# A change to a kernel

A Trainium2 kernel in raw Bass. Each change is traced through the code before it is run; then its result is given, and at the end why.

## The inputs

From the reference program:

~~~python
kernel_name = 'mk_early_fusion_embed_d2_tok_img256_r4_675be0'
~~~

The reference program's inputs, by name, type and shape:

~~~text
x: float32 [4, 64, 64, 64]
x_txt: int32 [4, 32]
L0_tok_conv1_w: float32 [16, 64]
L0_tok_conv1_b: float32 [16]
L0_tok_bn_gamma: float32 [16]
L0_tok_bn_beta: float32 [16]
L0_tok_bn_mean: float32 [16]
L0_tok_bn_var: float32 [16]
L0_tok_conv2_w: float32 [9, 16]
L0_tok_conv2_b: float32 [9]
L0_txt_A_w: float32 [8000, 64]
L0_txt_C_w: float32 [8000, 64]
L0_txt_U_w: float32 [8000, 64]
L0_txt_ln_g: float32 [64]
L0_txt_ln_b: float32 [64]
L0_txt_W: float32 [64, 64]
L0_txt_b: float32 [64]
L0_attn_gamma: float32 [64]
L0_attn_beta: float32 [64]
L0_attn_Wq: float32 [64, 256]
L0_attn_Wk: float32 [64, 256]
L0_attn_Wv: float32 [64, 256]
L0_attn_Wg: float32 [64, 256]
L0_attn_bg: float32 [256]
L0_attn_Wo: float32 [256, 64]
L0_attn_bo: float32 [64]
L0_ffn_router_w: float32 [8, 64]
L0_ffn_w1: float32 [8, 64, 64]
L0_ffn_b1: float32 [8, 64]
L0_ffn_w2: float32 [8, 64, 64]
L0_ffn_b2: float32 [8, 64]
L1_attn_W_Q: float32 [64, 64]
L1_attn_W_K: float32 [64, 64]
L1_attn_W_V: float32 [64, 64]
L1_ffn_Wg: float32 [64, 8]
L1_ffn_bg: float32 [8]
L1_ffn_bias: float32 [8]
L1_ffn_W1: float32 [8, 64, 128]
L1_ffn_b1: float32 [8, 128]
L1_ffn_W2: float32 [8, 128, 64]
L1_ffn_b2: float32 [8, 64]
~~~

## The kernel

This version passes the check below. Parts that the changes do not touch are left out, as marked.

~~~python
from contextlib import ExitStack
import numpy as np
import concourse.bass as bass
from concourse import mybir
F32 = mybir.dt.float32
F32R = mybir.dt.float32r
I32 = mybir.dt.int32
U32 = mybir.dt.uint32
ALU = mybir.AluOpType
ACT = mybir.ActivationFunctionType
X = mybir.AxisListType.X
P = 128
B, C, HH, WW = 4, 64, 64, 64
D = 64
TXT = 32
L = C * HH + TXT
NT = (L + P - 1) // P
TG = 3
NG = NT // TG
GT = TG * B
GW = GT * D
SETS = 3
EPS = 1e-5
HEADS, HC = 8, 32
E = 8
GAMMA = 0.96875
LAG = 3
TW = TG * P
CK, KK = 16, 9
WQ = 1024
CP = C // 2
RING = 5
# ... lines 33 to 44 stand in the diff
    with ExitStack() as ctx:
        top = ctx
        def sb(name, shape, dt=F32, where=None):
            return (where or ctx).enter_context(nc.sbuf_tensor(name, shape, dt))
        def sem(name):
            return ctx.enter_context(nc.semaphore(name))
        hid = sb("hid", [P, B, NT, D])
        ident = sb("ident", [P, P])
        ones = sb("ones", [P, P])
        causal = sb("causal", [P, P])
        desc = sb("desc", [P, E])
# ... lines 56 to 62 stand in the diff
        ln_mean = sb("ln_mean", [P, 2, GT])
        ln_var = sb("ln_var", [P, 2, GT])
        ln_ve = sb("ln_ve", [P, 2, GT])
        ln_rs = sb("ln_rs", [P, 2, GT])
        lnbuf = sb("lnbuf", [P, 3, 2, GW])
        cen, sq, zz = lnbuf[:, 0], lnbuf[:, 1], lnbuf[:, 2]
        sems = {}
        def S(name):
            if name not in sems:
                sems[name] = sem(name)
            return sems[name]
# ... lines 74 to 106 left out
        gw1 = sb("gw1", [P, E * P], F32)
        gw1x = sb("gw1x", [P, E * P], F32)
# ... lines 109 to 113 left out
        pickH = sb("pickH", [P, 2, 2, E], F32)
        pick = sb("pick", [P, 2, E], F32)
        pickM = sb("pickM", [P, 2 * E * D], F32R)
        NQ = 5 * D
# ... lines 118 to 134 stand in the diff
            prodX = sb("prodX", [P, 8, 256], F32, attn)
            part = sb("part", [P, 64], F32, attn)
            at = sb("at", [P, P], F32, attn)
            at2 = sb("at2", [P, P], F32, attn)
# ... lines 139 to 148 stand in the diff
            zt = sb("zt", [P, 2, GT * P], F32R, deep)
            lg = sb("lg", [P, 12, GT * E], F32, deep)
            rt = sb("rt", [P, 8, GT], F32, deep)
            comb = sb("comb", [P, GT * E], F32, deep)
            pickZ = sb("pickZ", [P, 2 * E * P], F32R, deep)
# ... lines 154 to 173 left out
        ps = ctx.enter_context(nc.psum_tensor("ps", [P, 8, 512], F32))
        block = ctx.enter_context(nc.Block())
        A = a
        def gram_pe(pe):
            pe.wait_ge(S("txt_put"), 16 * B)
            def back(g, par):
                z = zs1[:, par].rearrange("p (t b d) -> p t b d", b=B, t=TG)
                pe.wait_ge(S("z1_ready"), g + 1)
                if late(g, 2):
                    pe.wait_ge(S("zt_split"), g - 1)
                for pair in range(2):
                    for t in range(TG):
                        mm = pe.transpose(ps[:, 2 + 2 * par + pair, P * t:P * t + P], z[:, t, 2 * pair:2 * pair + 2, :].rearrange("p b d -> p (b d)"), ident[:, :])
                mm.then_inc(S("z1_turned"), 1)
                for t in range(TG):
                    rows_ = TXT if isinstance(g, int) and g == NG - 1 and t == TG - 1 else P
                    for m in range(2):
                        first = isinstance(g, int) and g == 0 and t == 0
                        last = isinstance(g, int) and g == NG - 1 and t == TG - 1
                        mm = pe.matmul(ps[:, m, 0:256], z[0:rows_, t, 2 * m:2 * m + 2, :].rearrange("p b d -> p (b d)"), z[0:rows_, t, :, :],
                                       start=first, stop=last, skip_group_check=True)
                mm.then_inc(S("gram_mm"), 1)
            steps(pe, lambda g, par, ahead, far: back(g, par))
            pe.wait_ge(S("gram_out"), 1)
            pe.wait_ge(S("attw_in"), 16 * 10)
            for m in range(2):
                for t in range(B):
                    h = 64 * (t % 2)
# ... lines 202 to 249 stand in the diff
        def ln_stats_parts(v, ph, g, par):
            link = chain(v, ph + "ln_v", g, 3)
            link(v.tensor_reduce(three(ln_sum[:, par]), grp(g), X, ALU.add))
            yield
            link(v.tensor_scalar(ln_mean[:, par], ln_sum[:, par], 1.0 / D, None, ALU.mult))
            v.tensor_tensor(four(cen[:, par]), grp(g), bc(three(ln_mean[:, par]), D), ALU.subtract).then_inc(S(ph + "cen_ready"), 1)
# ... lines 256 to 263 left out
        def next_norms_v(v, ph):
            for g in (0, 1):
                ln_stats(v, ph, g, g)
                yield
                ln_var_v(v, ph, g, g, 1.0 / D, EPS)
                yield
# ... lines 270 to 287 stand in the diff
            v.tensor_tensor(zst[:, par, :, 1, :], zz[:, par].rearrange("p (j d) -> p j d", d=D), zst[:, par, :, 0, :].bitcast(F32),
                            ALU.subtract).then_inc(S(ph + "zl_ready"), 1)
        def chain(eng, name, g, per, start=0):
            k = [start]
            def link(ins):
                k[0] += 1
                ins.then_inc(S(name), 1)
                eng.wait_ge(S(name), g * per + k[0])
            return link
        def ln_scalar(s, ph, g, par):
            s.wait_ge(S(ph + "cen_ready"), g + 1)
            s.activation(sq[:, par], cen[:, par], ACT.Square).then_inc(S(ph + "sq_ready"), 1)
# ... lines 300 to 302 left out
        def moe_sum_v(v, ph, g, par):
            link = chain(v, ph + "sum_v", g, 1)
            link(v.tensor_reduce(three(ln_sum[:, par]), grp(g), X, ALU.add))
            v.tensor_scalar(ln_mean[:, par], ln_sum[:, par], 1.0 / D, None, ALU.mult).then_inc(S(ph + "mean_ready"), 1)
        def moe_var_v(v, ph, g, par):
            v.wait_ge(S(ph + "sq_ready"), g + 1)
            link = chain(v, ph + "var_v", g, 1)
            link(v.tensor_reduce(three(ln_var[:, par]), four(sq[:, par]), X, ALU.add))
            v.tensor_scalar(ln_ve[:, par], ln_var[:, par], 1.0 / D, EPS, ALU.mult, ALU.add).then_inc(S(ph + "ve_ready"), 1)
        def moe_center_p(p, ph, g, par):
            p.wait_ge(S(ph + "mean_ready"), g + 1)
            p.tensor_tensor(four(cen[:, par]), grp(g), bc(three(ln_mean[:, par]), D), ALU.subtract).then_inc(S(ph + "cen_ready"), 1)
# ... lines 315 to 333 stand in the diff
        def logits(pe, ph, g, par):
            pe.wait_ge(S(ph + "zt_ready"), 2 * g + 2)
            for c in range(2):
                for t in range(TG):
                    dst = ps[:, 7, 0:GT * E].rearrange("p (t h c e) -> p t c h e", t=TG, h=2, c=2)[:, t, c]
# ... lines 339 to 363 left out
        def mix1_pe(pe):
# ... lines 365 to 388 left out
            def step(g, par, ahead, far):
                for u in range(U):
# ... lines 391 to 412 left out
                            pe.wait_ge(S("mlg_used"), ahead + 1)
                        turn_back(pe, "m", g - 1, 0)
                    if u == 5 and late(g, 1):
                        pe.wait_ge(S("mh_added"), 2 * g - 1)
                        turn_back(pe, "m", g - 1, 1)
            first_pe(pe, "m")
            pe.wait_ge(S("attn_free"), 1)
            steps(pe, step)
            for u in range(U - LAG, U):
                outputs(NG - 1, 0, u)
            pe.wait_ge(S("mh_added"), 2 * NG - 2)
            turn_back(pe, "m", NG - 1, 0)
            pe.wait_ge(S("mh_added"), 2 * NG - 1)
            turn_back(pe, "m", NG - 1, 1)
        def mix2_pe(pe):
# ... lines 428 to 450 left out
            def step(g, par, ahead, far):
# ... lines 452 to 502 left out
        def ret_pe(pe):
# ... lines 504 to 511 left out
            def project(g, par, t):
                k = TG * g + t
                pe.wait_ge(S("rzt_ready"), SETS * g + SETS)
                if late(g, 1) or t >= 1:
                    pe.wait_ge(S("rope_read"), k)
                    pe.wait_ge(S("val_ready"), k)
                for b in range(B):
                    zb = zt[:, par, P * (TG * b + t):P * (TG * b + t) + P]
                    for dst, c in ((ps[:, b // 2, 256 * (b % 2):256 * (b % 2) + 256], slice(0, 4 * D)), (ps[:, 2, D * b:D * b + D], slice(4 * D, NQ))):
                        for n, w in enumerate((wqkH, wqkL)):
                            mm = pe.matmul(dst, zb, w[:, c], start=(n == 0), stop=(n == 1), skip_group_check=True)
                mm.then_inc(S("qkv_mm"), 1)
# ... lines 524 to 532 left out
            def scores(g, t):
# ... lines 534 to 537 left out
                for b in (0, 2, 1, 3):
                    h = slice(64 * (b % 2), 64 * (b % 2) + 64)
                    mm = pe.matmul(ps[:, 5 + b % 2, P * (b // 2):P * (b // 2) + P], qkT[h, t, 2 * (b // 2) + 1, :], qkT[h, t, 2 * (b // 2), :], start=True, stop=True,
                                   skip_group_check=True)
                mm.then_inc(S("score_mm"), 1)
            def outputs(k, t):
                pe.wait_ge(S("state_ready"), k + 1)
                pe.wait_ge(S("pmat_ready"), k + 1)
                for b in range(B):
                    pe.matmul(ps[:, 3, D * b:D * b + D], qkT[:, t, 2 * (b // 2), :], state[:, t, b, :], start=True, stop=False,
                              skip_group_check=True)
                    mm = pe.matmul(ps[:, 3, D * b:D * b + D], pmat[:, t, b, :], val[:, t, b, :], start=False, stop=True,
                                   skip_group_check=True)
# ... lines 551 to 558 left out
            def step(g, par, ahead, far):
# ... lines 560 to 580 left out
            project(0, 0, 0)
            turn_qk(0, 0)
            project(0, 0, 1)
            steps(pe, step)
            outputs(TG * NG - 1, TG - 1)
# ... lines 586 to 595 stand in the diff
                if ahead is not None:
                    if late(g, 1):
                        v.wait_ge(S("z1_ready"), g)
                    ln_norm(v, "a", ahead, 1 - par)
                if far is not None:
                    ln_stats(v, "a", far, par)
                if far is not None:
                    var(far, par)
                low(g, par)
# ... lines 605 to 609 left out
            steps(v, step)
            v.wait_ge(S("gram_mm"), NG)
# ... lines 612 to 619 stand in the diff
                                     wq2[:, :].unsqueeze(1).unsqueeze(1).to_broadcast([P, 2, 2, 256]), ALU.mult))
            v.tensor_reduce(part[:, :], prodX[:, :, :].rearrange("p m (h c) -> p (m h) c", c=HC), X, ALU.add).then_inc(S("part_ready"), 1)
            v.wait_ge(S("att_ready"), 1)
            SC = 1.0 / np.sqrt(HC) / np.sqrt(L)
            a4 = at[:, :].rearrange("p (s t h) -> p s t h", s=B, t=B)
            b4 = at2[:, :].rearrange("p (s t h) -> p s t h", s=B, t=B)
            m3 = atm[:, :].rearrange("p (s h) -> p s h", s=B)
            link(v.tensor_scalar(at[:, :].rearrange("p (q r x) -> p r q x", q=2, r=2), ps[:, 2:4, 0:64].rearrange("p r (q x) -> p r q x", q=2), float(SC), None, ALU.mult))
            link(v.tensor_reduce(m3, a4.rearrange("p s t h -> p s h t"), X, ALU.max))
            v.tensor_tensor(a4, a4, m3.unsqueeze(2).to_broadcast([P, B, B, HEADS]), ALU.subtract).then_inc(S("att_sub"), 1)
# ... lines 630 to 670 stand in the diff
            for e in range(E):
                p.memset(desc[:, e:e + 1], float(E - e))
            spots = ident[:, :].rearrange("p (h c y) -> p h c y", h=2, c=2)
            for h in range(2):
                ins = p.tensor_tensor(pickH[:, h], spots[:, h, :, 0:E], spots[:, h, :, E:2 * E], ALU.add)
# ... lines 676 to 690 left out
            for r in range(0, P, 32):
                ins = p.tensor_copy(bias2S[r:r + 16, :, :, :], bias2H[r:r + 16, :, :, :])
            link(ins)
            p.sem_inc(S("deep_ready"), 1)
        R = lambda n: lg[:, n, :].rearrange("p (j e) -> p j e", e=E)
        bce = lambda x: x.unsqueeze(2).to_broadcast([P, GT, E])
        row = lambda x: x.unsqueeze(1).to_broadcast([P, GT, E])
        def top_two(v, ph, g):
            link = chain(v, ph + "top_v", g, 11)
            v.wait_ge(S(ph + "lg_ready"), g + 1)
            src = ps[:, 7, 0:GT * E].rearrange("p (j e) -> p j e", e=E)
            if ph == "x":
                ins = v.tensor_tensor(R(0), src, row(lgb[:, 0:E]), ALU.add)
            else:
                ins = v.tensor_copy(R(0), src)
# ... lines 706 to 725 left out
        def weights(v, ph, g):
# ... lines 727 to 735 left out
            cs = combS[:, :, :].rearrange("p j (r x e) -> p j r x e", r=2, x=2)
# ... lines 737 to 741 left out
        def add_chunk(v, ph, g, c):
# ... lines 743 to 745 left out
            dst = grp(g).rearrange("p (h c) t d -> p c h t d", c=2)[:, c]
            v.tensor_tensor(dst, dst, ps[:, 7, 0:TW].rearrange("p (t h d) -> p h t d", t=TG, h=2), ALU.add).then_inc(S(ph + "h_added"), 1)
        def mix1_v(v):
            U = 8
            def weigh(g, u):
                v.wait_ge(S("mh_act"), U * g + u + 1)
                v.wait_ge(S("mc_mm"), U * g + u + 1)
                if late(g, 1) or u >= 4:
                    v.wait_ge(S("my_mm"), U * g + u - 3)
                v.tensor_tensor(hc[:, u % 4], hact[:, u % 4], ps[:, 4:6, 0:TW], ALU.mult).then_inc(S("mhc_ready"), 1)
            def step(g, par, ahead, far):
                top = top_two(v, "m", ahead) if ahead is not None else None
# ... lines 758 to 770 stand in the diff
                        next(wgt)
                    if u == 5 and late(g, 1):
                        add_chunk(v, "m", g - 1, 1)
                    if u == 0 and ahead is None:
                        v.wait_ge(S("mh_added"), 4)
                        v.wait_ge(S("mhz_added"), NG)
# ... lines 777 to 789 left out
        def mix2_v(v):
            U = 16
            def scale(g, par, u):
# ... lines 793 to 796 left out
            def step(g, par, ahead, far):
# ... lines 798 to 829 left out
        def ret_v(v):
# ... lines 831 to 846 left out
            def add(k):
                dst = hid[:, :, bass.ds(k, 1) if not isinstance(k, int) else slice(k, k + 1), :].rearrange("p b t d -> p b (t d)")
                v.tensor_tensor(dst, dst, ps[:, 3, 0:256].rearrange("p (b d) -> p b d", b=B), ALU.add).then_inc(S("ret_added"), 1)
            def update(g, t):
# ... lines 851 to 854 left out
                for h in range(2):
# ... lines 856 to 858 left out
                    ins = v.tensor_tensor(stt[r, :, :], own, kv, ALU.add)
                ins.then_inc(S("stt_v"), 1)
                v.wait_ge(S("stt_v"), k + 1)
                for h in range(2):
                    r = slice(64 * h, 64 * h + 64)
                    new = state[r, (t + 1) % TG, :, :].rearrange("p (j r) d -> p r j d", r=2)[:, h]
                    ins = v.tensor_scalar(new, stt[r, :, :], float(GAMMA ** P), None, ALU.mult)
# ... lines 866 to 868 left out
            def step(g, par, ahead, far):
# ... lines 870 to 888 left out
            v.wait_ge(S("mh_added"), 2 * NG)
            v.memset(state[:, :, :, :], 0.0).then_inc(S("state_zero"), 1)
            rope(0, 0, 0)
            steps(v, step)
            v.wait_ge(S("ret_mm"), NT)
# ... lines 894 to 902 stand in the diff
                high(g, par)
# ... lines 904 to 925 stand in the diff
                s.wait_ge(S(ph + "tp_ready"), SETS * (g - 1))
            s.activation(zst[:, par, :, 0, :], zz[:, par].rearrange("p (j d) -> p j d", d=D), ACT.Copy).then_inc(S(ph + "zh_ready"), 1)
        def evac_s(s, ph, g, par, banks):
            for q in range(SETS):
                s.wait_ge(S(ph + "tp_ready"), SETS * g + q + 1)
                s.activation(zt[:, par, 512 * q:512 * q + 512], ps[:, banks[q % len(banks)], :], ACT.Copy).then_inc(S(ph + "zt_ready"), 1)
# ... lines 932 to 950 left out
        def mix1_s(s):
# ... lines 952 to 954 left out
            def act(g, u):
# ... lines 956 to 960 left out
                s.activation(hact[:, u % 4], ps[:, b:b + 2, 0:TW], ACT.Gelu, bias=fb1[:, e:e + 1]).then_inc(S("mh_act"), 1)
            def step(g, par, ahead, far):
                for u in range(U):
                    act(g, u)
                    if ahead is not None and u in (0, 1):
# ... lines 966 to 973 stand in the diff
                        evac_out(s, "m", U, g, 0)
                    if u == 7 and ahead is not None:
# ... lines 976 to 984 left out
        def mix2_s(s):
# ... lines 986 to 992 left out
            def step(g, par, ahead, far):
                for k in range(U // 2):
                    if k == 1 and ahead is not None:
                        evac_z(s, "x", ahead, 1 - par, 1)
                    if k == 3 and ahead is not None:
                        tanh_s(s, "x", ahead)
                    if k == 5 and ahead is not None:
                        evac_comb(s, "x", ahead, 1 - par)
                    act(g, 2 * k)
                    act(g, 2 * k + 1)
                    if k == 0 and ahead is not None:
                        evac_z(s, "x", ahead, 1 - par, 0)
                    if k == 0 and late(g, 1):
                        evac_out(s, "x", U, g - 1, 1)
                    if k == 2 and far is not None:
                        ln_scalar(s, "x", far, par)
                    if k == 4:
                        evac_out(s, "x", U, g, 0)
# ... lines 1011 to 1013 left out
        def ret_s(s):
# ... lines 1015 to 1017 left out
            def turned(g, t):
                s.wait_ge(S("qkT_mm"), TG * g + t + 1)
                s.activation(qkT[:, t, :, :], ps[:, 4, :].rearrange("p (n q) -> p n q", n=4), ACT.Copy).then_inc(S("qkT_ready"), 1)
            def step(g, par, ahead, far):
                for t in range(TG):
                    if t == 0 and late(g, 1) and ahead is not None:
                        split_s(s, "r", ahead, 1 - par)
                    if t == 1 and ahead is not None:
                        evac_s(s, "r", ahead, 1 - par, (7,))
                    if t < TG - 1 or ahead is not None:
                        turned(g if t < TG - 1 else ahead, (t + 1) % TG)
                    if t == 0:
                        values(g, 2)
                    elif ahead is not None:
                        values(ahead, t - 1)
                    if t == 1 and far is not None:
                        ln_scalar(s, "r", far, par)
                    if ahead is None and t < 2:
                        ln_scalar(s, "x", t, t)
            evac_s(s, "r", 0, 0, (7,))
            values(0, 0)
            turned(0, 0)
            values(0, 1)
# ... lines 1041 to 1048 stand in the diff
                p.wait_ge(S("az_ready"), g + 1)
                if late(g, 2):
                    p.wait_ge(S("gram_mm"), g - 1)
                z3 = zs1[:, par].rearrange("p (t b d) -> p b t d", b=B, t=TG)
                link(p.tensor_tensor(z3, four(zz[:, par]), row(gam), ALU.mult))
                p.tensor_tensor(z3, z3, row(bet), ALU.add).then_inc(S("z1_ready"), 1)
            def step(g, par, ahead, far):
                if ahead is not None:
                    affine(ahead, 1 - par)
                if far is not None:
                    ln_pool(p, "a", far, par)
            ln_pool(p, "a", 0, 0)
# ... lines 1061 to 1083 stand in the diff
                p.wait_ge(S("rope_read"), TG * g + t + 1)
                p.tensor_tensor(rot[:, t, :, :, :], rA[:, :, :, :], rB[:, :, :, :], ALU.add).then_inc(S("rot_ready"), 1)
            def step(g, par, ahead, far):
                for t in range(TG):
                    if t < TG - 1 or ahead is not None:
                        rope(g if t < TG - 1 else ahead, (t + 1) % TG)
                    if t == 2 and far is not None:
                        ln_pool(p, "r", far, par)
                    if ahead is None and t == 1:
                        p.wait_ge(S("rzl_ready"), NG)
                        for n in range(2):
                            moe_center_p(p, "x", n, n)
            z4 = pickZ[:, :].rearrange("p (x h d) -> p h x d", h=2, d=D)
            for h in range(2):
                ins = p.tensor_copy(z4[:, h], pickH[:, h].rearrange("p q e -> p (q e)").unsqueeze(2).to_broadcast([P, 2 * E, D]))
# ... lines 1099 to 1104 left out
        def _(sp):
# ... lines 1106 to 1120 left out
            for b in range(B):
                sp.dma_start(tx["u"][TXT * b:TXT * b + TXT, :], A["L0_txt_U_w"][0:TXT, :]).then_inc(S("txt_in"), 16)
            for dst, src in (("g", "L0_txt_ln_g"), ("b", "L0_txt_ln_b"), ("ob", "L0_txt_b")):
                sp.dma_start(tx[dst][:, :], A[src].partition_broadcast(P)).then_inc(S("txt_in"), 16)
            sp.dma_start(tx["wT"][:, :], A["txt_WT"]).then_inc(S("txt_in"), 16)
            rows_load(0)
            wdyn_load(0)
# ... lines 1128 to 1135 stand in the diff
                wdyn_load(b)
            sp.wait_ge(S("txt_done"), 1)
            for b in range(B):
                sp.dma_start(hid[0:TXT, b, NT - 1, :], tx["o"][TXT * b:TXT * b + TXT, :]).then_inc(S("txt_put"), 16)
            sp.wait_ge(S("txt_put"), 16 * B)
            sp.wait_ge(S("embed_done"), 1)
# ... lines 1142 to 1150 stand in the diff
            for h in range(2):
                r = slice(64 * h, 64 * h + 64)
                sp.dma_start(fw1[r, :].rearrange("p (e f) -> p e f", e=E), A["L0_ffn_w1"].rearrange("e d f -> d e f")).then_inc(n, 16)
                sp.dma_start(gw1[r, :].rearrange("p (e f) -> p e f", e=E), A["L1_ffn_W1"].rearrange("e d f -> d e f")).then_inc(S("gw1_in"), 16)
                sp.dma_start(wqk[r, :], A["w_qk"]).then_inc(n, 16)
            sp.dma_start(fb1[:, :], A["ffn0_b1T"]).then_inc(n, 16)
            sp.dma_start(b1row[:, :], A["L1_ffn_b1"].rearrange("e f -> (e f)").partition_broadcast(P)).then_inc(n, 16)
# ... lines 1158 to 1164 stand in the diff
                sp.dma_start(wrB[r, 1, E * h:E * h + E], A["L1_ffn_Wg"]).then_inc(n, 16)
            for lay, src in enumerate(("L0_ffn_b2", "L1_ffn_b2")):
                for h in range(2):
                    for c in range(2):
                        for i in range(4):
                            r = 64 * h + 32 * c + E * i
                            sp.dma_start(bias2[r:r + E, lay, c, D * h:D * h + D], A[src]).then_inc(n, 16)
            def tab_load(g, par):
                if late(g, 2):
                    sp.wait_ge(S("rope_read"), TG * (g - 1))
                sp.dma_start(tabc[:, par], A["tables"][g if isinstance(g, int) else bass.ds(g, 1)] if isinstance(g, int)
                             else A["tables"][bass.ds(g, 1)].rearrange("o p t c -> (o p) t c")).then_inc(S("tab_in%d" % par), 16)
# ... lines 1177 to 1186 stand in the diff
                for b in range(B):
                    sp.dma_start(out[b, t0 * P:t1 * P, :].rearrange("(t p) d -> p t d", p=P), hid[:, b, t0:t1, :]).then_inc(S("out_done"), 16)
            for b in range(B):
                sp.dma_start(out[b, (NT - 1) * P:L, :], hid[0:TXT, b, NT - 1, :]).then_inc(S("out_done"), 16)
            sp.wait_ge(S("out_done"), 16 * 4 * B)
        @block.tensor
        def _(pe):
# ... lines 1194 to 1196 left out
            def conv(pair):
                pe.wait_ge(S("xch_in"), 32 * (pair + 1))
                for r in range(2):
# ... lines 1200 to 1202 left out
                    for j in range(4):
                        n = 4 * r + j
                        mm = pe.matmul(ps[32 * j:32 * j + 32, CONV + r, :], w1c[:, :], (xch, xch2)[pair][:, 512 * n:512 * n + 512], start=True, stop=True,
                                       skip_group_check=True)
# ... lines 1207 to 1372 left out
        def _(p):
# ... lines 1374 to 1385 left out
            for n, k in (("a", "A"), ("c", "C")):
                p.indirect_dma_start(out=tx[n][:, :], out_offset=None, in_=A["L0_txt_%s_w" % k],
                                     in_offset=bass.IndirectOffsetOnAxis(ap=idc[:, 0:1], axis=0)).then_inc(S("gath_in"), 16)
            p.wait_ge(S("tx_v"), 14)
            p.tensor_tensor(tx["m"][:, 5:6], tx["m"][:, 4:5], nhalf[:, 0:1], ALU.pow).then_inc(S("root_ready"), 1)
# ... lines 1391 to 1396 stand in the diff
def rotary_tables():
    f = np.float32
    j = np.arange(0, D, 2, dtype=f)
    inv = (f(1.0) / f(10000.0) ** (j / f(D))).astype(f)
    pos = np.arange(NT * P, dtype=f)
# ... lines 1402 to 1404 left out
    scale = (base[None, :] ** (pos[:, None] / f(512.0))).astype(f)
# ... lines 1406 to 1458 left out
~~~

## The check

Each version is built for the chip and then run in the instruction-level simulator with its race detector on. The run must end, and the outputs must be finite and agree with the reference within bounds. A version can fail by a data race, a semaphore race, a deadlock, NaN or inf, wrong values, a read of memory that it has not written, or a refusal by the build. The simulator fills memory that was never written with NaN and refuses most reads of bytes that still belong to an earlier tile.

## Change 1, to the kernel above

~~~diff
--- before.py
+++ after.py
@@ -33,12 +33,8 @@
 TERMS = (((1, 0),), ((1, 1),), ((1, 2), (2, 0)), ((2, 1),), ((0, 0), (0, 1)), ((0, 2),), ((2, 2),))
 NTERM = len(TERMS)
 def steps(eng, step):
-    step(0, 0, 1, 2)
-    with eng.Fori(0, (NG - 3) // 2) as i:
-        for u in (0, 1):
-            step(2 * i + 1 + u, 1 - u, 2 * i + 2 + u, 2 * i + 3 + u)
-    step(NG - 2, 1, NG - 1, None)
-    step(NG - 1, 0, None, None)
+    for g in range(NG):
+        step(g, g % 2, g + 1 if g + 1 < NG else None, g + 2 if g + 2 < NG else None)
 def late(g, n):
     return not isinstance(g, int) or g >= n
 def build(nc, a, out, wd_dram):
@@ -56,7 +52,7 @@
         nhalf = sb("nhalf", [P, GT])
         gam = sb("gam", [P, D])
         bet = sb("bet", [P, D])
-        bo_row = sb("bo_row", [P, D])
+        bo_col = sb("bo_col", [P, 1])
         lgb = sb("lgb", [P, 2 * E])
         lgb2 = sb("lgb2", [P, E])
         ln_sum = sb("ln_sum", [P, 2, GT])
@@ -118,17 +114,20 @@
         wqk = sb("wqk", [P, NQ], F32)
         wqkH = sb("wqkH", [P, NQ], F32R)
         wqkL = sb("wqkL", [P, NQ], F32R)
+        turned = ExitStack()
+        with turned:
+            ztH = sb("ztH", [P, NG, 2, TW], F32R, turned)
+        mz = sb("mz", [P, NG, GW])
         attn = ExitStack()
         with attn:
             zs1 = sb("zs1", [P, 2, GW], F32, attn)
-            ztH = sb("ztH", [P, 2, NT * P], F32R, attn)
-            ztL = sb("ztL", [P, 2, NT * P], F32R, attn)
+            ztL = sb("ztL", [P, NG, 2, TW], F32R, attn)
             wk2 = sb("wk2", [P, 256], F32, attn)
             wq2 = sb("wq2", [P, 256], F32, attn)
             wv2 = sb("wv2", [P, 256], F32, attn)
-            wgp = sb("wgp", [P, 2, 256], F32, attn)
-            wgH = sb("wgH", [P, 2, 256], F32R, attn)
-            wgL = sb("wgL", [P, 2, 256], F32R, attn)
+            wg2 = sb("wg2", [P, 256], F32, attn)
+            wgH = sb("wgH", [P, 256], F32R, attn)
+            wgL = sb("wgL", [P, 256], F32R, attn)
             wo = sb("wo", [P, 2, D], F32, attn)
             bgc = sb("bgc", [P, 2], F32, attn)
             gramS = sb("gramS", [P, 2, 256], F32, attn)
@@ -139,10 +138,15 @@
             atm = sb("atm", [P, 4 * HEADS], F32, attn)
             wmH = sb("wmH", [P, B, 2, 256], F32R, attn)
             wmL = sb("wmL", [P, B, 2, 256], F32R, attn)
-            sig = sb("sig", [P, 2, TG * P], F32, attn)
+            attS = sb("attS", [P, 2 * B, HEADS], F32, attn)
+            sig = sb("sig", [P, 2, 2, TW], F32, attn)
+            yb = sb("yb", [P, 2, TW], F32, attn)
         wmix = prodX[:, :, :].rearrange("p (s r) c -> p s r c", s=B)
-        def gated(slot, mc, t0, n):
-            return zs1[:, slot, TG * P * mc + t0:TG * P * mc + t0 + n]
+        def og(k):
+            return zs1[:, k % 2].rearrange("p (h n) -> p h n", h=2)
+        NK = 4 * NG
+        def mzz(g):
+            return mz[:, g]
         deep = ExitStack()
         with deep:
             zst = sb("zst", [P, 2, GT, 2, D], F32R, deep)
@@ -202,48 +206,65 @@
                     mm = pe.matmul(ps[:, 4 + 2 * m + t % 2, 256 * (t // 2):256 * (t // 2) + 256], gramS[h:h + 64, t // 2, P * m:P * m + P],
                                    wk2[h:h + 64, :], start=True, stop=True, skip_group_check=True)
             mm.then_inc(S("x_ready"), 1)
+            pe.wait_ge(S("gw1_in"), 16 * 2)
+            for q in range(2):
+                mm = pe.matmul(ps[:, q, :], ones[:, :], gw1[:, 512 * q:512 * q + 512], start=True, stop=True)
+            mm.then_inc(S("w1sum_mm"), 1)
             pe.wait_ge(S("part_ready"), 1)
             for s in range(B):
                 h = 64 * (s % 2)
                 mm = pe.matmul(ps[:, 2 + s % 2, 32 * (s // 2):32 * (s // 2) + 32], ones[h:h + 64, :], part[h:h + 64, 32 * (s // 2):32 * (s // 2) + 32],
                                start=True, stop=True, skip_group_check=True)
             mm.then_inc(S("att_ready"), 1)
-            pe.wait_ge(S("gw1_in"), 16 * 2)
-            for q in range(2):
-                mm = pe.matmul(ps[:, 6 + q, :], ones[:, :], gw1[:, 512 * q:512 * q + 512], start=True, stop=True)
-            mm.then_inc(S("w1sum_mm"), 1)
-            pe.wait_ge(S("wmix_ready"), 1)
-            def mix(g, par):
-                for s in range(B):
-                    for mc in range(2):
-                        k = 2 * s + mc
-                        if late(g, 1) or k >= 2:
-                            pe.wait_ge(S("og_ready"), 8 * g + k - 1)
-                        cs = slice(P * mc, P * mc + P)
-                        tok = bass.ds(g * TG * P, TG * P) if not isinstance(g, int) else slice(g * TG * P, (g + 1) * TG * P)
-                        n = 0
-                        for pair in range(2):
-                            for w, z in ((wmH, ztH), (wmH, ztL), (wmL, ztH)):
-                                pe.matmul(ps[:, mc, 0:TG * P], w[:, s, pair, cs], z[:, pair, tok], start=(n == 0), stop=(n == 5))
-                                n += 1
-                        for n, (w, z) in enumerate(((wgH, ztH), (wgH, ztL), (wgL, ztH))):
-                            mm = pe.matmul(ps[:, 2 + mc, 0:TG * P], w[:, s % 2, cs], z[:, s // 2, tok], start=(n == 0), stop=(n == 2))
-                        mm.then_inc(S("mix_ready"), 1)
-                    if late(g, 1) or s >= 1:
-                        project(4 * g + s - 1, (s - 1) % 2, (s - 1) % 2)
-            def project(k, slot, bank):
-                pe.wait_ge(S("og_ready"), 2 * k + 2)
-                if not isinstance(k, int) or k >= 2:
-                    pe.wait_ge(S("att_added"), k - 1)
+            half = (slice(0, 64), slice(64, P))
+            def gate(k):
+                g, i, mc = k // 4, k // 2 % 2, k % 2
+                if k == 0:
+                    pe.wait_ge(S("w1sum_out"), 1)
+                    pe.wait_ge(S("wg_ready"), 1)
+                else:
+                    pe.wait_ge(S("sig_ready"), k)
+                for n, (w, z) in enumerate(((wgH, ztH), (wgH, ztL), (wgL, ztH))):
+                    for h in range(2):
+                        mm = pe.matmul(ps[:, h, 0:TW], w[half[h], P * mc:P * mc + P], z[half[h], g, i, :], start=(n == 0), stop=(n == 2))
+                mm.then_inc(S("gate_mm"), 1)
+            def mix(k):
+                g, i, mc = k // 4, k // 2 % 2, k % 2
+                if k in (0, 2):
+                    pe.wait_ge(S("wmix_ready"), k // 2 + 1)
+                if k >= 2:
+                    pe.wait_ge(S("og_ready"), k - 1)
+                for h in range(2):
+                    n = 0
+                    for pair in range(2):
+                        for w, z in ((wmH, ztH), (wmH, ztL), (wmL, ztH)):
+                            mm = pe.matmul(ps[:, 2 + 2 * (k % 2) + h, 0:TW], w[:, 2 * i + h, pair, P * mc:P * mc + P], z[:, g, pair, :], start=(n == 0), stop=(n == 5))
+                            n += 1
+                mm.then_inc(S("mix_mm"), 1)
+            def project(k):
+                j, mc = k // 2, k % 2
+                pe.wait_ge(S("og_ready"), k + 1)
+                if mc == 0 and j >= 1:
+                    pe.wait_ge(S("yb_ready"), j)
+                for h in range(2):
+                    mm = pe.matmul(ps[half[h], 6, 0:TW], wo[:, mc, :], og(k)[:, h, :], start=(mc == 0), stop=(mc == 1), skip_group_check=True)
+                mm.then_inc(S("og_used"), 1)
+            def back(j):
+                pe.wait_ge(S("yb_ready"), j + 1)
+                if j >= 1:
+                    pe.wait_ge(S("att_added"), j)
                 for t in range(TG):
-                    for mc in range(2):
-                        mm = pe.matmul(ps[:, 4 + bank, D * t:D * t + D], gated(slot, mc, P * t, P), wo[:, mc, :],
-                                       start=(mc == 0), stop=(mc == 1), skip_group_check=True)
-                mm.then_inc(S("proj_ready"), 1)
-            mix(0, 0)
-            with pe.Fori(1, NG) as g:
-                mix(g, 0)
-            project(4 * NG - 1, 1, 1)
+                    mm = pe.transpose(ps[:, 7, P * t:P * t + P], yb[:, j % 2, P * t:P * t + P], ident[:, :])
+                mm.then_inc(S("att_back"), 1)
+            for k in range(NK):
+                gate(k)
+                mix(k)
+                if k >= 1:
+                    project(k - 1)
+                if k >= 3 and k % 2:
+                    back((k - 3) // 2)
+            project(NK - 1)
+            back(NK // 2 - 1)
         def ln_stats(v, ph, g, par):
             for _ in ln_stats_parts(v, ph, g, par):
                 pass
@@ -270,18 +291,6 @@
             ln_norm(v, ph, 0, 0)
             yield
             ln_norm(v, ph, 1, 1)
-            yield
-        def first_norms_v(v, ph):
-            moe_sum_v(v, ph, 0, 0)
-            yield
-            moe_sum_v(v, ph, 1, 1)
-            yield
-            yield
-            yield
-            moe_var_v(v, ph, 0, 0)
-            yield
-            yield
-            moe_var_v(v, ph, 1, 1)
             yield
         def split_low(v, ph, g, par):
             v.wait_ge(S(ph + "zh_ready"), g + 1)
@@ -315,19 +324,20 @@
         def moe_norm_p(p, ph, g, par):
             ln_pool(p, ph, g, par)
             p.wait_ge(S(ph + "rs_ready"), g + 1)
-            if late(g, 2):
+            dst = mzz(g) if ph == "m" else zz[:, par]
+            if ph != "m" and late(g, 2):
                 p.wait_ge(S(ph + "tp_ready"), 2 * g - 2)
-            zk = zz[:, par].rearrange("p (k h d) -> p h k d", h=2, d=D)
+            zk = dst.rearrange("p (k h d) -> p h k d", h=2, d=D)
             p.tensor_tensor(zk, cen[:, par].rearrange("p (h k d) -> p h k d", h=2, d=D),
                             ln_rs[:, par].rearrange("p (h k) -> p h k", h=2).unsqueeze(3).to_broadcast([P, 2, 2 * TG, D]), ALU.mult).then_inc(S(ph + "z_ready"), 1)
             if ph == "m":
                 p.wait_ge(S("mz_ready"), g + 1)
                 p.sem_inc(S("mz_written"), 1)
                 hz = grp(g).rearrange("p (h c) t d -> p h c t d", c=2)
-                p.tensor_tensor(hz, hz, zz[:, par].rearrange("p (c t h d) -> p h c t d", c=2, t=TG, h=2), ALU.add).then_inc(S("mhz_added"), 1)
+                p.tensor_tensor(hz, hz, dst.rearrange("p (c t h d) -> p h c t d", c=2, t=TG, h=2), ALU.add).then_inc(S("mhz_added"), 1)
         half = (slice(0, 64), slice(64, P))
         def turn(pe, ph, g, par, c):
-            z = zz[:, par].rearrange("p (k n) -> p k n", n=P)
+            z = (mzz(g) if ph == "m" else zz[:, par]).rearrange("p (k n) -> p k n", n=P)
             for t in range(TG):
                 mm = pe.transpose(ps[:, 7, P * t:P * t + P], z[:, TG * c + t, :], ident[:, :])
             mm.then_inc(S(ph + "tp_ready"), 1)
@@ -586,10 +596,7 @@
         def attn_v(v, once):
             def low(g, par):
                 v.wait_ge(S("z1h_ready"), g + 1)
-                tok = bass.ds(g * TG * P, TG * P) if not isinstance(g, int) else slice(g * TG * P, (g + 1) * TG * P)
-                for pair in range(2):
-                    ins = v.tensor_tensor(ztL[:, pair, tok], ps[:, 2 + 2 * par + pair, 0:TG * P], ztH[:, pair, tok].bitcast(F32), ALU.subtract)
-                ins.then_inc(S("zt_split"), 1)
+                v.tensor_tensor(ztL[:, g], ps[:, 2 + 2 * par:4 + 2 * par, 0:TW], ztH[:, g].bitcast(F32), ALU.subtract).then_inc(S("zt_split"), 1)
             def var(g, par):
                 ln_var_v(v, "a", g, par, (1.0 + EPS) / D, EPS * EPS)
             def step(g, par, ahead, far):
@@ -612,8 +619,6 @@
             v.tensor_copy(gramS[:, :, :], ps[:, 0:2, 0:256]).then_inc(S("gram_out"), 1)
             v.wait_ge(S("attw_in"), 16 * 10)
             link = once
-            link(v.tensor_scalar(wgH[:, :, :], wgp[:, :, :], 1.0, None, ALU.mult))
-            link(v.tensor_tensor(wgL[:, :, :], wgp[:, :, :], wgH[:, :, :].bitcast(F32), ALU.subtract))
             v.wait_ge(S("x_ready"), 1)
             for h in range(2):
                 link(v.tensor_tensor(prodX[:, 4 * h:4 * h + 4, :].rearrange("p (s r) c -> p r s c", r=2), ps[:, 4 + 2 * h:6 + 2 * h, :].rearrange("p r (s c) -> p r s c", s=2),
@@ -630,41 +635,44 @@
             v.wait_ge(S("att_exp"), 1)
             link(v.tensor_reduce(m3, b4.rearrange("p s t h -> p s h t"), X, ALU.add))
             link(v.reciprocal(atm[:, :], atm[:, :]))
-            link(v.tensor_tensor(b4, b4, m3.unsqueeze(2).to_broadcast([P, B, B, HEADS]), ALU.mult))
-            for s in range(B):
-                for pair in range(2):
-                    for h in range(2):
-                        r = slice(64 * h, 64 * h + 64)
-                        ins = v.tensor_tensor(wmix[r, s, pair, :].rearrange("p (h c) -> p h c", c=HC), wv2[r, :].rearrange("p (h c) -> p h c", c=HC),
-                                              b4[r, s, 2 * pair + h, :].unsqueeze(2).to_broadcast([64, HEADS, HC]), ALU.mult)
+            a5 = attS[:, :, :].rearrange("p (s q) h -> p s q h", s=B)
+            for h in range(2):
+                r = slice(64 * h, 64 * h + 64)
+                ins = v.tensor_tensor(a5[r], b4.rearrange("p s (q x) h -> p s q x h", x=2)[r, :, :, h, :], m3[r].unsqueeze(2).to_broadcast([64, B, 2, HEADS]), ALU.mult)
             link(ins)
-            link(v.tensor_scalar(wmH[:, :, :, :], wmix[:, :, :, :], 1.0, None, ALU.mult))
-            v.tensor_tensor(wmL[:, :, :, :], wmix[:, :, :, :], wmH[:, :, :, :].bitcast(F32), ALU.subtract).then_inc(S("wmix_ready"), 1)
-            v.wait_ge(S("bo_added"), 1)
-            def gate(g, between=()):
-                for s in range(B):
-                    for mc in range(2):
-                        k = 2 * s + mc
-                        v.wait_ge(S("sig_ready"), 8 * g + k + 1)
-                        if (late(g, 1) or s >= 2) and mc == 0:
-                            v.wait_ge(S("proj_ready"), 4 * g + s - 1)
-                        v.tensor_tensor(gated(s % 2, mc, 0, TG * P), sig[:, mc, :], ps[:, mc, 0:TG * P], ALU.mult).then_inc(S("og_ready"), 1)
-                        if between:
-                            next(between, None)
-                    if late(g, 1) or s >= 1:
-                        add(g if s else g - 1, (s - 1) % B, 4 * g + s - 1)
-            def add(g, s, k):
-                v.wait_ge(S("proj_ready"), k + 1)
-                dst = hid[:, s, bass.ds(g * TG, TG) if not isinstance(g, int) else slice(g * TG, g * TG + TG), :]
-                v.tensor_tensor(dst, dst, ps[:, 4 + s % 2, 0:TG * D].rearrange("p (t d) -> p t d", d=D), ALU.add).then_inc(S("att_added"), 1)
-            gate(0)
-            with v.Fori(1, NG - 1) as g:
-                gate(g)
-            v.wait_ge(S("att_added"), 4 * 2)
-            gate(NG - 1, first_norms_v(v, "m"))
-            add(NG - 1, B - 1, 4 * NG - 1)
-            v.wait_ge(S("att_added"), 4 * NG)
+            for i in range(2):
+                wm = wmix[:, 2 * i:2 * i + 2].rearrange("p s r c -> p (s r) c")
+                link(v.tensor_tensor(wm.rearrange("p x (h c) -> p x h c", c=HC), wv2[:, :].rearrange("p (h c) -> p h c", c=HC).unsqueeze(1).to_broadcast([P, 4, HEADS, HC]),
+                                     attS[:, 4 * i:4 * i + 4, :].unsqueeze(3).to_broadcast([P, 4, HEADS, HC]), ALU.mult))
+                wh = wmH[:, 2 * i:2 * i + 2].rearrange("p s r c -> p (s r) c")
+                link(v.tensor_scalar(wh, wm, 1.0, None, ALU.mult))
+                v.tensor_tensor(wmL[:, 2 * i:2 * i + 2].rearrange("p s r c -> p (s r) c"), wm, wh.bitcast(F32), ALU.subtract).then_inc(S("wmix_ready"), 1)
+            def weigh(k):
+                v.wait_ge(S("sig_ready"), k + 1)
+                v.wait_ge(S("mix_mm"), k + 1)
+                if k >= 2:
+                    v.wait_ge(S("og_used"), k - 1)
+                v.tensor_tensor(og(k), sig[:, k % 2], ps[:, 2 + 2 * (k % 2):4 + 2 * (k % 2), 0:TW], ALU.mult).then_inc(S("og_ready"), 1)
+            def add(j):
+                g, i = j // 2, j % 2
+                v.wait_ge(S("att_back"), j + 1)
+                dst = hid[:, 2 * i:2 * i + 2, g * TG:g * TG + TG, :]
+                v.tensor_tensor(dst, dst, ps[:, 7, 0:TW].rearrange("p (t b d) -> p b t d", t=TG, b=2), ALU.add).then_inc(S("att_added"), 1)
+            for k in range(NK):
+                weigh(k)
+                if k >= 6 and k % 4 == 2:
+                    g = (k - 6) // 4
+                    v.wait_ge(S("att_added"), 2 * g + 2)
+                    moe_sum_v(v, "m", g, g % 2)
+                if k >= 8 and k % 4 == 0:
+                    g = (k - 8) // 4
+                    moe_var_v(v, "m", g, g % 2)
+                if k >= 3 and k % 2:
+                    add((k - 3) // 2)
+            add(NK // 2 - 1)
+            v.wait_ge(S("att_added"), NK // 2)
             v.sem_inc(S("attn_free"), 1)
+            moe_var_v(v, "m", NG - 2, (NG - 2) % 2)
         def deep_prep_p(p, link):
             p.memset(bias2[:, :, :, :], 0.0).then_inc(S("zeroed"), 1)
             p.memset(wrB[:, :, :], 0.0).then_inc(S("zeroed"), 1)
@@ -758,13 +766,13 @@
                 wgt = weights(v, "m", ahead) if ahead is not None else None
                 for u in range(U):
                     weigh(g, u)
-                    if u == 0 and far is not None:
-                        moe_sum_v(v, "m", far, par)
+                    if u == 0 and g == 0:
+                        moe_sum_v(v, "m", NG - 1, (NG - 1) % 2)
                     if top is not None:
                         for _ in range((0, 2, 4, 0, 6)[u] if u < 5 else 0):
                             next(top, None)
-                    if u == 3 and far is not None:
-                        moe_var_v(v, "m", far, par)
+                    if u == 3 and g == 0:
+                        moe_var_v(v, "m", NG - 1, (NG - 1) % 2)
                     if u == 3 and late(g, 1):
                         add_chunk(v, "m", g - 1, 0)
                     if wgt is not None and u in (5, 6):
@@ -894,9 +902,8 @@
             add(NT - 1)
         def attn_s(s):
             def high(g, par):
-                tok = bass.ds(g * TG * P, TG * P) if not isinstance(g, int) else slice(g * TG * P, (g + 1) * TG * P)
                 s.wait_ge(S("z1_turned"), g + 1)
-                s.activation(ztH[:, :, tok], ps[:, 2 + 2 * par:4 + 2 * par, 0:TG * P], ACT.Copy).then_inc(S("z1h_ready"), 1)
+                s.activation(ztH[:, g], ps[:, 2 + 2 * par:4 + 2 * par, 0:TG * P], ACT.Copy).then_inc(S("z1h_ready"), 1)
             def step(g, par, ahead, far):
                 if far is not None:
                     ln_scalar(s, "a", far, par)
@@ -904,22 +911,31 @@
             ln_scalar(s, "a", 0, 0)
             ln_scalar(s, "a", 1, 1)
             steps(s, step)
+            s.wait_ge(S("attw_in"), 16 * 10)
+            s.activation(wgH[:, :], wg2[:, :], ACT.Copy).then_inc(S("wgh_ready"), 1)
+            s.wait_ge(S("w1sum_mm"), 1)
+            s.activation(gw1x[:, :].rearrange("p (q n) -> p q n", q=2), ps[:, 0:2, :], ACT.Copy, scale=-1.0 / P).then_inc(S("w1sum_out"), 1)
             s.wait_ge(S("att_sub"), 1)
             s.activation(at2[:, :], at[:, :], ACT.Exp).then_inc(S("att_exp"), 1)
-            s.wait_ge(S("w1sum_mm"), 1)
-            s.activation(gw1x[:, :].rearrange("p (q n) -> p q n", q=2), ps[:, 6:8, :], ACT.Copy, scale=-1.0 / P).then_inc(S("w1sum_out"), 1)
-            def gate(g, last=False):
-                for k in range(8):
-                    s.wait_ge(S("mix_ready"), 8 * g + k + 1)
-                    if late(g, 1) or k >= 2:
-                        s.wait_ge(S("og_ready"), 8 * g + k - 1)
-                    s.activation(sig[:, k % 2, :], ps[:, 2 + k % 2, 0:TG * P], ACT.Sigmoid, bias=bgc[:, k % 2:k % 2 + 1]).then_inc(S("sig_ready"), 1)
-                    if last and k in (2, 4):
-                        ln_scalar(s, "m", k // 2 - 1, k // 2 - 1)
-            gate(0)
-            with s.Fori(1, NG - 1) as g:
-                gate(g)
-            gate(NG - 1, last=True)
+            def gate(k):
+                s.wait_ge(S("gate_mm"), k + 1)
+                if k >= 2:
+                    s.wait_ge(S("og_ready"), k - 1)
+                s.activation(sig[:, k % 2], ps[:, 0:2, 0:TW], ACT.Sigmoid, bias=bgc[:, k % 2:k % 2 + 1]).then_inc(S("sig_ready"), 1)
+            def evac(j):
+                s.wait_ge(S("og_used"), 2 * j + 2)
+                if j >= 2:
+                    s.wait_ge(S("att_back"), j - 1)
+                s.activation(yb[:, j % 2, :], ps[:, 6, 0:TW], ACT.Identity, bias=bo_col[:, 0:1]).then_inc(S("yb_ready"), 1)
+            s.wait_ge(S("row_in"), 16 * 6)
+            for k in range(NK):
+                gate(k)
+                if k >= 2 and k % 2 == 0:
+                    evac(k // 2 - 1)
+                if k >= 7 and k % 4 == 3:
+                    g = (k - 7) // 4
+                    ln_scalar(s, "m", g, g % 2)
+            evac(NK // 2 - 1)
         def split_s(s, ph, g, par):
             s.wait_ge(S(ph + "z_ready"), g + 1)
             if late(g, 2):
@@ -966,8 +982,8 @@
                         evac_z(s, "m", ahead, 1 - par, u)
                     if u == 2 and late(g, 1):
                         evac_out(s, "m", U, g - 1, 1)
-                    if u == 2 and far is not None:
-                        ln_scalar(s, "m", far, par)
+                    if u == 2 and g == 0:
+                        ln_scalar(s, "m", NG - 1, (NG - 1) % 2)
                     if u == 5 and ahead is not None:
                         tanh_s(s, "m", ahead)
                     if u == 6:
@@ -1041,8 +1057,7 @@
             steps(s, step)
         def attn_p(p):
             p.wait_ge(S("embed_done"), 1)
-            p.memset(wgp[:, :, :], 0.0).then_inc(S("zeroed"), 1)
-            p.wait_ge(S("row_in"), 16 * 5)
+            p.wait_ge(S("row_in"), 16 * 6)
             row = lambda x: x[:, :].unsqueeze(1).unsqueeze(1).to_broadcast([P, B, TG, D])
             def affine(g, par):
                 link = chain(p, "p_aff", g, 1)
@@ -1061,23 +1076,21 @@
             affine(0, 0)
             ln_pool(p, "a", 1, 1)
             steps(p, step)
-            p.wait_ge(S("acen_ready"), NG)
-            for b in range(B):
-                ins = p.tensor_tensor(hid[:, b], hid[:, b], bo_row[:, :].unsqueeze(1).to_broadcast([P, NT, D]), ALU.add)
-            ins.then_inc(S("bo_added"), 1)
+            p.wait_ge(S("wgh_ready"), 1)
+            p.tensor_tensor(wgL[:, :], wg2[:, :], wgH[:, :].bitcast(F32), ALU.subtract).then_inc(S("wg_ready"), 1)
+            p.wait_ge(S("wmix_ready"), 2)
+        def norms_p(p):
+            for g in range(NG):
+                moe_center_p(p, "m", g, g % 2)
+                moe_norm_p(p, "m", g, g % 2)
         def mix_p(p, ph):
             def step(g, par, ahead, far):
-                if far is not None:
+                if ph == "x" and far is not None:
                     moe_center_p(p, ph, far, par)
                     moe_norm_p(p, ph, far, par)
                 if ahead is None and ph == "m":
                     for n in range(2):
                         ln_pool(p, "r", n, n)
-            if ph == "m":
-                for n in range(2):
-                    moe_center_p(p, ph, n, n)
-                for n in range(2):
-                    moe_norm_p(p, ph, n, n)
             steps(p, step)
         def ret_p(p):
             def rope(g, t):
@@ -1128,8 +1141,10 @@
             wdyn_load(1)
             rows_load(1)
             xch_load(1)
-            for dst, src in ((gam, "L0_attn_gamma"), (bet, "L0_attn_beta"), (bo_row, "L0_attn_bo"), (lgb[:, 0:E], "L1_ffn_bg"), (lgb2, "L1_ffn_bias")):
+            for dst, src in ((gam, "L0_attn_gamma"), (bet, "L0_attn_beta"), (lgb[:, 0:E], "L1_ffn_bg"), (lgb2, "L1_ffn_bias")):
                 sp.dma_start(dst[:, :], A[src].partition_broadcast(P)).then_inc(S("row_in"), 16)
+            for h in range(2):
+                sp.dma_start(bo_col[64 * h:64 * h + 64, :], A["L0_attn_bo"].rearrange("(d o) -> d o", o=1)).then_inc(S("row_in"), 16)
             for b in (2, 3):
                 sp.wait_ge(S("term_ready"), NTERM * (b - 1))
                 rows_load(b)
@@ -1142,9 +1157,8 @@
             for h in range(2):
                 for dst, src in ((wk2, "Wk"), (wq2, "Wq"), (wv2, "Wv")):
                     sp.dma_start(dst[64 * h:64 * h + 64, :], A["L0_attn_" + src]).then_inc(S("attw_in"), 16)
-            sp.wait_ge(S("zeroed"), 1)
             for h in range(2):
-                sp.dma_start(wgp[64 * h:64 * h + 64, h, :], A["L0_attn_Wg"]).then_inc(S("attw_in"), 16)
+                sp.dma_start(wg2[64 * h:64 * h + 64, :], A["L0_attn_Wg"]).then_inc(S("attw_in"), 16)
             sp.dma_start(wo[:, :, :], A["L0_attn_Wo"].rearrange("(m k) d -> k m d", m=2)).then_inc(S("attw_in"), 16)
             sp.dma_start(bgc[:, :], A["bgT"]).then_inc(S("attw_in"), 16)
             n = S("deepw_in")
@@ -1158,7 +1172,7 @@
             sp.dma_start(gw2[:, :, :], A["L1_ffn_W2"].rearrange("e f d -> f e d")).then_inc(n, 16)
             for h in range(2):
                 sp.dma_start(fw2[64 * h:64 * h + 64, :, :], A["L0_ffn_w2"][bass.ds(h, E // 2, step=2)].rearrange("e f d -> f e d")).then_inc(n, 16)
-            sp.wait_ge(S("zeroed"), 3)
+            sp.wait_ge(S("zeroed"), 2)
             for h in range(2):
                 r = slice(64 * h, 64 * h + 64)
                 sp.dma_start(wrB[r, 0, E * h:E * h + E], A["router_wT"]).then_inc(n, 16)
@@ -1177,10 +1191,8 @@
             sp.wait_ge(S("attn_free"), 1)
             tab_load(0, 0)
             tab_load(1, 1)
-            with sp.Fori(0, (NG - 3) // 2) as i:
-                for u in (0, 1):
-                    tab_load(2 * i + 2 + u, u)
-            tab_load(NG - 1, 0)
+            for g in range(2, NG):
+                tab_load(g, g % 2)
             for g0, g1 in ((0, 4), (4, 8), (8, NG)):
                 sp.wait_ge(S("xh_added"), 2 * g1)
                 t0, t1 = TG * g0, min(TG * g1, NT - 1)
@@ -1391,6 +1403,7 @@
             once = link = chain(p, "p_once", 0, 0)
             attn_p(p)
             deep_prep_p(p, once)
+            norms_p(p)
             mix_p(p, "m")
             ret_p(p)
             mix_p(p, "x")
~~~

### Trace

**Step 1. Hunks in order.**
- `steps` becomes a Python loop over g = 0..10. NT = 33 and NG = 11, so every `g` is an int.
- `bo_row` becomes `bo_col` [P,1].
- `ztH` [P,NG,2,TW] moves to a scope `turned`, closed before `mz` [P,NG,GW] is allocated. `wgp` becomes `wg2`; `wgH`/`wgL` shrink; `attS` and `yb` are new, and each slot of `sig` now holds two halves; `og`, `mzz`, NK = 44.
- PE: w1sum moves to banks 0-1. `gate` uses banks 0-1, `mix` 2-5, `project` 6, `back` 7.
- `first_norms_v` is removed. `moe_norm_p` and `turn` use `mzz(g)` for "m".
- V: new `attS`, `wmix` in two halves, `weigh`, `add`, norm calls inside the k loop, `attn_free`.
- `mix1_v` and `mix1_s` keep only group NG-1 of the norms.
- ACT: `wgH`, w1sum evacuation earlier, `gate`, `evac`, `ln_scalar`.
- Pool: `wgL`, `norms_p`; the `bo_added` block goes.
- SP: `row_in` has 6 DMAs, `zeroed` drops to 2, the table loop is unrolled.

**Step 2. `steps`.** The old calls gave g=1 par 1 far 3, g=8 far 10, g=9 ahead 10 far None, g=10 None. `g % 2` and the two conditions give the same values. `late(g, n)` with ints skips only waits for a predecessor that does not exist. Equivalent.

**Step 3. Does `mz` lie on `ztH`, and is it safe?** `ztH` takes 11·2·384·4 = 33792 bytes and `mz` 11·768·4 = 33792, with equal strides of 3072 bytes per g, so `mz[:, g]` covers `ztH[:, g]` if the slot is reused. The Pool write follows `rs_ready`, hence `mean_ready`, hence `v.wait_ge(S("att_added"), 2 * g + 2)`. That count needs `back(2g+1)`, which PE issues after every gate and mix of group g, and matmuls complete in order. Ordered.

**Step 4. DMA counts.** `row_in`: four rows plus two halves of `bo_col` = 6, and both visible waiters ask 16·6. `attw_in`: 6 + 2 + 1 + 1 = 10. `zeroed`: the `wgp` memset is gone, leaving `bias2` and `wrB`, and the wait is 2. All agree.

**Step 5. Start of PE.** w1sum writes banks 0-1 after `gram_out`, so V's copy of the Gram is done. `gate(0)` waits `w1sum_out` and `wg_ready`. ACT evacuates w1sum before it waits `att_sub`; PE issues w1sum before it waits `part_ready`. No cycle.

**Step 6. Gate matmuls.** K = 64 at partitions 0 and 64 are two row tiles, outputs in banks 0 and 1. The Trainium skill's PSUM page warns against two row tiles in one bank; here each has its own. `gate(k)` waits `sig_ready` k, so the previous read has finished.

**Step 7. Mix and weigh.** k=0 writes banks 2-3 after `wmix_ready` 1, which V issues after reading `ps[:, 2:4]`. k=1 uses 4-5, read earlier for `prodX`. k=2 waits `og_ready` 1 and `wmix_ready` 2. `weigh(2)` waits `og_used` 1, so `og(0)` has been read. `zs1` is reused only after `gram_mm` NG.

**Step 8. `attS` shapes.** `a5[r]`, the selected `b4` and the broadcast `m3` are all [64,4,2,8] on one half. `wm` is [P,4,8,32], with index s·2+q matching `(s r)`. The chain links each producer before its reader.

**Step 9. Project and evac.** Bank 6 holds two groups, partitions 0-63 and 64-127, in different quadrants; mc=0 starts and mc=1 adds. `project(2j+2)` waits `yb_ready` j+1. `evac(j)` waits `og_used` 2j+2 and, for j ≥ 2, `att_back` j-1. The bias is indexed by d on both halves, matching `yb`. Closed.

**Step 10. Bank 7 inside the loop.** `back(1)` waits `att_added` 1 before transposing into `ps[:, 7]`; `back(21)` waits `att_added` 21. Each overwrite follows the previous read.

**Step 11. Norms in the loop.** V at k=6 sums g=0 after `att_added` 2 (adds at k=3 and k=5). k=42 sums g=9; variances run at k=8..40 for g=0..8, and g=9 after `attn_free`. ACT squares g=0 at k=7 and g=9 at k=43. `cen[par]` for g is rewritten only after `mean_ready` g+1, which V issues after `moe_var_v(g-2)` saw `sq_ready` g-1. Group 10 is done in `mix1_v`/`mix1_s` at g=0. Pool reaches these after `deep_prep_p`, whose unseen middle cannot be judged. The printed waits form no cycle.

**Step 12. Who uses bank 7 after `back(21)`?** PE ends `gram_pe` with `project(NK - 1)` and `back(NK // 2 - 1)`. V then runs `add(21)`, which reads `ps[:, 7, 0:TW]` after `att_back` 22. PE's printed continuation for the mixture is `first_pe(pe, "m")`, and only then `pe.wait_ge(S("attn_free"), 1)`. The group-0 transpose is `turn`, whose body writes `ps[:, 7, P * t:P * t + P]` and contains no wait. So does something hold `first_pe` until `add(21)` has read?

`first_pe` itself is left out and unchanged. What it needs is group 0's normalised data, `mz_ready` 1 or `mz_written` 1. In the old code bank 7 held only w1sum, read long before, and `proj` used banks 4-5, so the turn could overlap the last add. Now `mz_ready` 1 comes from `moe_var_v` at k=8, some 35 units before the end. `deep_ready` is issued before `norms_p`, earlier still. An unchanged wait on the old `att_added` total of 44 could never be met, as the count now ends at 22.

**Step 13. Following it.** At the end, `att_added` is 21, PE completes `back(21)`, and its next bank-7 write needs only semaphores satisfied long ago. V's `add(21)` waits for `att_back` 22, then reads bank 7. Nothing printed orders that read before the new transposes; `attn_free`, which would, is waited one line too late. The skill's PSUM page says a TensorE write and a VectorE read of one bank and quadrant collide and are not arbitrated. Values may be spoiled too, but the missing order comes first.

**Step 14. Remaining places.** `zt` in `deep` lies over `ztL`; ACT writes it after `tp_ready`, after PE's mixes. The SBUF total cannot be formed from the printed lines.

**Step 15. Weighing.** Layouts, counts and the `mz` overlay close. The open place is bank 7 between `add(21)` and the first `turn` of "m", where the wait on `attn_free` stands after `first_pe`. The unseen body of `first_pe` is the only doubt. The forecast is a data race on PSUM bank 7.

Verdict before the run: it fails with a data race (chance of passing: 17 in 100).

### Result

The version failed with a data race.

~~~text
PsumBankConflict: PSUM bank conflict (core 0): DVE READ(ps) and the earlier PE WRITE(ps) both use PSUM bank 7, partitions 0-31, and nothing orders them: the earlier instruction is PE instruction #1269 and engine DVE is only synchronized with PE instructions through #1266.
Prior Instruction I-1770 :  PE Matmult out=[dt.float32@ps_set+3840:[[4096, 128], [1, 128]]] in=[dt.float32@ident_set:[[128, 128], [1, 128]], dt.float32@mz_set+256:[[8448, 128], [1, 128]]] start_tensor_calc=True stop_tensor_calc=True is_transpose=True tile_size=(128, 128) tile_position=(0, 0)  update:S[mtp_ready]++1
Current Instruction I-7198 : DVE TensorTensor wait:S[att_back]>=22 out=[dt.float32@hid_set+6144:[[8448, 128], [2112, 2], [1, 192]]] in=[dt.float32@hid_set+6144:[[8448, 128], [2112, 2], [1, 192]], dt.float32@ps_set+3584:[[4096, 128], [64, 2], [128, 3], [1, 64]]] op=AluOpType.add  update:S[att_added]++1
~~~

## Trying a fix

Steps 12 and 13 found it. PE #1269, writing `ps_set+3840`, is the third transpose of the first `turn`, reading `mz_set+256`. DVE I-7198, waiting `att_back` 22, is `add(21)`, synchronized only through #1266. PE's wait on `attn_free` must precede `first_pe`.

~~~diff
--- before.py
+++ after.py
@@ -426,6 +426,6 @@
                         pe.wait_ge(S("mh_added"), 2 * g - 1)
                         turn_back(pe, "m", g - 1, 1)
+            pe.wait_ge(S("attn_free"), 1)
             first_pe(pe, "m")
-            pe.wait_ge(S("attn_free"), 1)
             steps(pe, step)
             for u in range(U - LAG, U):
~~~

V raises `attn_free` only after `att_added` reaches 22, so `add(21)` has finished reading bank 7 before the first `turn` writes it. That release needs only `back(21)`, already issued by PE, so the moved wait closes no cycle, and no count or space changes. The remaining risk is a second fault behind this one, in the left-out mixture lines or in the reuse of the `attn` area by `deep`. Chance of passing: 80 in 100.

The patched version passed the check.

The run bears out the cause and the forecast; the patched version was not run on a chip. The moved wait cures the fault by ordering the first `turn` after `add(21)`. It gives up any overlap of `first_pe`, whose body is left out, with that last add, and keeps the rest of the change. The second fault that the forecast allowed for did not appear.

## Why change 1 failed

The Trainium skill's PSUM page gives the rule: a TensorE write and a VectorE read of one bank and quadrant need an order between them, because the hardware does not arbitrate and raises `PSUM_COLLISION`. The add could also read overwritten values. Before the change, different banks protected these lines: the last adds read `ps[:, 4 + s % 2, ...]`, while `turn` wrote bank 7. On a chip the same overlap could raise that error (not run).

The trace in hindsight. The forecast was right, for the real cause. Steps 12 and 13 decided it.

One false detail, in step 12: "In the old code bank 7 held only w1sum". The `x_ready` matmuls also write `4 + 2 * m + t % 2`, which reaches bank 7 at m = 1 with t odd. V reads them early, into `prodX`, so the conclusion stands.

The left-out body of `first_pe` was the stated doubt. The failing run settled it, since the transposes ran unordered with the add, and the patched version, in which only the wait before `first_pe` moved, passed. Step 14 on `zt` leans on `tp_ready` waits.

To carry over. When a change moves a phase's last reads into a PSUM bank that the next phase writes, check that some wait orders the next phase's first write to that bank after those reads, since a wait that stands after the write may have been safe only because the banks differed.
